# Layer-0 attention: the per-pair copy of V from the ring into `v_cur` moves from GpSimd to ScalarE

A Trainium2 kernel in raw Bass, reviewed for correctness before it was run.

## The reference

~~~python
import numpy as np
import jax
import jax.numpy as jnp
def _softmax(x, axis=-1):
    return jax.nn.softmax(x, axis=axis)
def _gelu(x):
    return jax.nn.gelu(x, approximate=True)
def _silu(x):
    return jax.nn.silu(x)
def _sigmoid(x):
    return jax.nn.sigmoid(x)
def _layernorm(x, axis=-1, eps=1e-05):
    m = jnp.mean(x, axis=axis, keepdims=True)
    v = jnp.var(x, axis=axis, keepdims=True)
    return (x - m) / jnp.sqrt(v + eps)
def _scatter_add(tgt, idx, src, axis=0):
    return tgt.at[idx].add(src)
def _segment_sum(src, seg, n):
    return jax.ops.segment_sum(src, seg, n)
kernel_name = 'mk_recurrent_d2_jaxref_r4_da5a5f'
def setup_inputs(seed: int=0):
    np.random.seed(seed)
    _w = jnp.asarray
    def _L0_attn_setup():
        import jax, jax.numpy as jnp
        import numpy as np
        HEADS = 16
        DIM_HEAD = 64
        B, T, C = (4, 512, 256)
        def apply_rope(x):
            d = x.shape[-1]
            seq_len = x.shape[1]
            inv_freq = 1.0 / 10000.0 ** (jnp.arange(0, d, 2, dtype=jnp.float32) / d)
            pos = jnp.arange(seq_len, dtype=jnp.float32)
            ang = pos[:, None] * inv_freq[None, :]
            sin = jnp.sin(ang)[None]
            cos = jnp.cos(ang)[None]
            x1, x2 = (x[..., 0::2], x[..., 1::2])
            rot = jnp.stack([x1 * cos - x2 * sin, x1 * sin + x2 * cos], axis=-1)
            return rot.reshape(x.shape)
        key = jax.random.key(seed)
        ks = jax.random.split(key, 6)
        inner = HEADS * DIM_HEAD
        w = 0.02
        return {'x': jax.random.normal(ks[0], (B, T, C), dtype=jnp.float32), 'Wq': jax.random.normal(ks[1], (C, inner), dtype=jnp.float32) * w, 'Wk': jax.random.normal(ks[2], (C, inner), dtype=jnp.float32) * w, 'Wv': jax.random.normal(ks[3], (C, inner), dtype=jnp.float32) * w, 'Wo': jax.random.normal(ks[4], (inner, C), dtype=jnp.float32) * w, 'bo': jnp.zeros((C,), dtype=jnp.float32)}
    _L0_attn_in = _L0_attn_setup()
    def _L0_ffn_setup():
        import jax, jax.numpy as jnp
        import numpy as np
        DIM = 256
        HIDDEN = 768
        SCALE = 1.0 / 127.0
        def _dequant(w_int, dtype):
            return w_int.astype(dtype) * jnp.asarray(SCALE, dtype)
        key = jax.random.key(seed)
        k_x, k_g, k_u, k_d = jax.random.split(key, 4)
        x = jax.random.normal(k_x, (4, 512, DIM), dtype=jnp.float32)
        w_gate = jax.random.randint(k_g, (HIDDEN, DIM), -127, 128, dtype=jnp.int32)
        w_up = jax.random.randint(k_u, (HIDDEN, DIM), -127, 128, dtype=jnp.int32)
        w_down = jax.random.randint(k_d, (DIM, HIDDEN), -127, 128, dtype=jnp.int32)
        return {'x': x, 'w_gate': w_gate, 'w_up': w_up, 'w_down': w_down}
    _L0_ffn_in = _L0_ffn_setup()
    def _L1_attn_setup():
        import jax, jax.numpy as jnp
        import numpy as np
        EMBED_DIM = 256
        NUM_HEADS = 16
        HEAD_DIM = EMBED_DIM // NUM_HEADS
        key = jax.random.key(seed)
        ks = jax.random.split(key, 9)
        s = 1.0 / np.sqrt(EMBED_DIM)
        mk = lambda k: jax.random.uniform(k, (EMBED_DIM, EMBED_DIM), jnp.float32, -s, s)
        bk = lambda k: jax.random.uniform(k, (EMBED_DIM,), jnp.float32, -s, s)
        return {'input_tensor': jax.random.normal(ks[0], (4, 512, EMBED_DIM), jnp.float32), 'wq': mk(ks[1]), 'bq': bk(ks[2]), 'wk': mk(ks[3]), 'bk_': bk(ks[4]), 'wv': mk(ks[5]), 'bv': bk(ks[6]), 'wo': mk(ks[7]), 'bo': bk(ks[8])}
    _L1_attn_in = _L1_attn_setup()
    def _L1_ffn_setup():
        import jax, jax.numpy as jnp
        import numpy as np
        D_MODEL = 256
        D_FF = 704
        N_EXPERTS = 8
        key = jax.random.key(seed)
        k_in, k1, k2, k3 = jax.random.split(key, 4)
        scale = 0.02
        inputs = jax.random.normal(k_in, (4, N_EXPERTS * 512, D_MODEL), dtype=jnp.float32)
        w1 = jax.random.normal(k1, (N_EXPERTS, D_MODEL, D_FF), dtype=jnp.float32) * scale
        w3 = jax.random.normal(k3, (N_EXPERTS, D_MODEL, D_FF), dtype=jnp.float32) * scale
        w2 = jax.random.normal(k2, (N_EXPERTS, D_FF, D_MODEL), dtype=jnp.float32) * scale
        return {'inputs': inputs, 'w1': w1, 'w3': w3, 'w2': w2}
    _L1_ffn_in = _L1_ffn_setup()
    _d = {'L0_attn_x': _L0_attn_in['x'], 'L0_attn_Wq': _L0_attn_in['Wq'], 'L0_attn_Wk': _L0_attn_in['Wk'], 'L0_attn_Wv': _L0_attn_in['Wv'], 'L0_attn_Wo': _L0_attn_in['Wo'], 'L0_attn_bo': _L0_attn_in['bo'], 'L0_ffn_w_gate': _L0_ffn_in['w_gate'], 'L0_ffn_w_up': _L0_ffn_in['w_up'], 'L0_ffn_w_down': _L0_ffn_in['w_down'], 'L1_attn_wq': _L1_attn_in['wq'], 'L1_attn_bq': _L1_attn_in['bq'], 'L1_attn_wk': _L1_attn_in['wk'], 'L1_attn_bk_': _L1_attn_in['bk_'], 'L1_attn_wv': _L1_attn_in['wv'], 'L1_attn_bv': _L1_attn_in['bv'], 'L1_attn_wo': _L1_attn_in['wo'], 'L1_attn_bo': _L1_attn_in['bo'], 'L1_ffn_w1': _L1_ffn_in['w1'], 'L1_ffn_w3': _L1_ffn_in['w3'], 'L1_ffn_w2': _L1_ffn_in['w2']}
    _x0 = _d['L0_attn_x']
    _d['L0_attn_x'] = jax.random.normal(jax.random.fold_in(jax.random.key(seed), 1), (8, 512, 256), dtype=_x0.dtype)
    del _x0
    return _d
def reference(L0_attn_x, L0_attn_Wq, L0_attn_Wk, L0_attn_Wv, L0_attn_Wo, L0_attn_bo, L0_ffn_w_gate, L0_ffn_w_up, L0_ffn_w_down, L1_attn_wq, L1_attn_bq, L1_attn_wk, L1_attn_bk_, L1_attn_wv, L1_attn_bv, L1_attn_wo, L1_attn_bo, L1_ffn_w1, L1_ffn_w3, L1_ffn_w2):
    def _L0_attn_ref(x, Wq, Wk, Wv, Wo, bo):
        import jax, jax.numpy as jnp
        import numpy as np
        HEADS = 16
        DIM_HEAD = 64
        B, T, C = (4, 512, 256)
        def apply_rope(x):
            d = x.shape[-1]
            seq_len = x.shape[1]
            inv_freq = 1.0 / 10000.0 ** (jnp.arange(0, d, 2, dtype=jnp.float32) / d)
            pos = jnp.arange(seq_len, dtype=jnp.float32)
            ang = pos[:, None] * inv_freq[None, :]
            sin = jnp.sin(ang)[None]
            cos = jnp.cos(ang)[None]
            x1, x2 = (x[..., 0::2], x[..., 1::2])
            rot = jnp.stack([x1 * cos - x2 * sin, x1 * sin + x2 * cos], axis=-1)
            return rot.reshape(x.shape)
        b, t, c = x.shape
        h, d = (HEADS, DIM_HEAD)
        scale = d ** (-0.5)
        def split_heads(z):
            return z.reshape(b, t, h, d).transpose(0, 2, 1, 3).reshape(b * h, t, d)
        q = split_heads(x @ Wq)
        k = split_heads(x @ Wk)
        v = split_heads(x @ Wv)
        q = apply_rope(q)
        k = apply_rope(k)
        sim = jnp.einsum('bid,bjd->bij', q, k) * scale
        causal = jnp.tril(jnp.ones((t, t), dtype=bool))
        sim = jnp.where(causal[None], sim, -jnp.inf)
        attn = jax.nn.softmax(sim, axis=-1)
        out = jnp.einsum('bij,bjd->bid', attn, v)
        out = out.reshape(b, h, t, d).transpose(0, 2, 1, 3).reshape(b, t, h * d)
        return out @ Wo + bo
    def _L0_ffn_ref(x, w_gate, w_up, w_down):
        import jax, jax.numpy as jnp
        import numpy as np
        DIM = 256
        HIDDEN = 768
        SCALE = 1.0 / 127.0
        def _dequant(w_int, dtype):
            return w_int.astype(dtype) * jnp.asarray(SCALE, dtype)
        wg = _dequant(w_gate, x.dtype)
        wu = _dequant(w_up, x.dtype)
        wd = _dequant(w_down, x.dtype)
        gate = jnp.einsum('bsd,hd->bsh', x, wg)
        up = jnp.einsum('bsd,hd->bsh', x, wu)
        h = jax.nn.silu(gate) * up
        return jnp.einsum('bsh,dh->bsd', h, wd)
    def _L1_attn_ref(input_tensor, wq, bq, wk, bk_, wv, bv, wo, bo):
        import jax, jax.numpy as jnp
        import numpy as np
        EMBED_DIM = 256
        NUM_HEADS = 16
        HEAD_DIM = EMBED_DIM // NUM_HEADS
        B, S, E = input_tensor.shape
        H, D = (NUM_HEADS, HEAD_DIM)
        q = input_tensor @ wq.T + bq
        k = input_tensor @ wk.T + bk_
        v = input_tensor @ wv.T + bv
        q = q.reshape(B, S, H, D).transpose(0, 2, 1, 3)
        k = k.reshape(B, S, H, D).transpose(0, 2, 1, 3)
        v = v.reshape(B, S, H, D).transpose(0, 2, 1, 3)
        scores = jnp.einsum('bhsd,bhtd->bhst', q, k) / jnp.sqrt(jnp.float32(D))
        attn = jax.nn.softmax(scores, axis=-1)
        out = jnp.einsum('bhst,bhtd->bhsd', attn, v)
        out = out.transpose(0, 2, 1, 3).reshape(B, S, E)
        return out @ wo.T + bo
    def _L1_ffn_ref(inputs, w1, w3, w2):
        import jax, jax.numpy as jnp
        import numpy as np
        D_MODEL = 256
        D_FF = 704
        N_EXPERTS = 8
        B, T, D = inputs.shape
        E = w1.shape[0]
        C = T // E
        x = inputs.reshape(B, E, C, D)
        gate = jnp.einsum('becd,edf->becf', x, w1)
        up = jnp.einsum('becd,edf->becf', x, w3)
        h = jax.nn.silu(gate) * up
        out = jnp.einsum('becf,efd->becd', h, w2)
        return out.reshape(B, T, D)
    x = L0_attn_x
    xn = _layernorm(x, axis=-1)
    s = _L0_attn_ref(xn, L0_attn_Wq, L0_attn_Wk, L0_attn_Wv, L0_attn_Wo, L0_attn_bo)
    g = _silu(_L0_ffn_ref(xn, L0_ffn_w_gate, L0_ffn_w_up, L0_ffn_w_down))
    x = x + s * g
    xn = _layernorm(x, axis=-1)
    s = _L1_attn_ref(xn, L1_attn_wq, L1_attn_bq, L1_attn_wk, L1_attn_bk_, L1_attn_wv, L1_attn_bv, L1_attn_wo, L1_attn_bo)
    g = _silu(_L1_ffn_ref(xn, L1_ffn_w1, L1_ffn_w3, L1_ffn_w2))
    x = x + s * g
    return x
_drawn_inputs = setup_inputs
def setup_inputs(seed=0):
    import zlib
    import numpy as np
    out = dict(_drawn_inputs(seed))
    spreads = {'L0_attn_bo': (0.0, 0.1)}
    factors = {'L1_attn_wq': 8.0,
     'L1_attn_bq': 8.0,
     'L1_attn_wk': 8.0,
     'L1_attn_wv': 8.0,
     'L1_attn_bv': 8.0,
     'L1_attn_wo': 8.0,
     'L1_attn_bo': 32.319,
     'L1_ffn_w1': 8.0,
     'L1_ffn_w3': 8.0,
     'L1_ffn_w2': 8.0,
     'L1_attn_bk_': 8.0}
    for name, (base, spread) in spreads.items():
        noise = np.random.default_rng([zlib.crc32(name.encode()), seed]).standard_normal(out[name].shape)
        drawn = base * np.exp(spread * noise) if base else spread * noise
        out[name] = jnp.asarray(drawn.astype(out[name].dtype))
    for name, factor in factors.items():
        out[name] = (out[name] * factor).astype(out[name].dtype)
    return out
~~~

## The kernel before

This version passed the check below.

Parts that the change does not touch are left out, as marked.

~~~python
from contextlib import ExitStack
import numpy as np
import concourse.bass as bass
from concourse import mybir
from concourse.alu_op_type import AluOpType as ALU
ACT = mybir.ActivationFunctionType
AXX = mybir.AxisListType.X
F32 = mybir.dt.float32
F32R = mybir.dt.float32r
BF16 = mybir.dt.bfloat16
I32 = mybir.dt.int32
P = 128
B, T, C = 8, 512, 256
NT = T // P
NC = C // P
EPS = 1e-5
H0, D0 = 16, 64
NP0 = H0 // 2
PC0 = 6 * D0
F0 = 768
NF0 = F0 // P
DEQ = 1.0 / 127.0
# ... lines 23 to 28 left out
CE = T // E1
SOFF = [0, 128, 384, 768]
PTOFF = [0, 512, 1024, 896]
NEG = -1.0e30
def rope_tables():
    inv = (np.float32(1.0) / np.float32(10000.0) ** (np.arange(0, D0, 2, dtype=np.float32) / np.float32(D0))).astype(np.float32)
    ang = (np.arange(T, dtype=np.float32)[:, None] * inv[None, :]).astype(np.float32).astype(np.float64)
    t = np.stack([np.cos(ang), np.sin(ang), -np.sin(ang)], 1).astype(np.float32)
    return np.ascontiguousarray(t.reshape(NT, P, 3, D0 // 2).transpose(1, 0, 2, 3))
class Names:
    pass
class Mem:
    def __init__(self, nc, ctx):
        self.nc, self.ctx = nc, ctx
    def sb(self, name, shape, dt=F32):
        return self.ctx.enter_context(self.nc.sbuf_tensor(name, shape, dt))
    def ps(self, name, shape, dt=F32):
        return self.ctx.enter_context(self.nc.psum_tensor(name, shape, dt))
    def sem(self, name):
        return self.ctx.enter_context(self.nc.semaphore(name))
# ... lines 49 to 66 left out
def load_layer0(nc, m, c, io):
# ... lines 68 to 75 left out
    c.rstd = m.sb("rstd", [P, B * NT])
    c.rope = m.sb("rope", [P, NT, 3, D0 // 2])
    c.bo = m.sb("bo", [P, C])
    with ExitStack() as ctx:
# ... lines 80 to 105 left out
        with nc.Block() as block:
# ... lines 107 to 121 left out
            def _(act):
                for i in range(NC):
                    act.wait_ge(wq_in[i], 16)
                    v = wq_raw[:, i, :].rearrange("p (h n) -> p h n", n=PC0)
                    o = c.wq_hi[:, i, :].rearrange("p (h n) -> p h n", n=PC0)
                    act.mul(o[:, :, 0:2 * D0], v[:, :, 0:2 * D0], 1.0 / 8.0).then_inc(hi_done, 1)
                    act.copy(o[:, :, 2 * D0:], v[:, :, 2 * D0:]).then_inc(hi_done, 1)
                act.wait_ge(wo_in, 16)
                act.copy(c.wo_hi[:], wo_raw[:]).then_inc(hi_done, 1)
# ... lines 131 to 141 left out
            def _(dve):
                dve.memset(eps[:], EPS).then_inc(eps_set, 1)
                for half in range(2):
# ... lines 145 to 148 left out
                    o = c.wq_lo[:, i, :].rearrange("p (h n) -> p h n", n=PC0)
                    dve.scalar_tensor_tensor(out=o[:, :, 0:2 * D0], in0=v[:, :, 0:2 * D0], scalar=1.0 / 8.0,
                                             in1=h[:, :, 0:2 * D0], op0=ALU.mult, op1=ALU.subtract).then_inc(lo_done, 1)
                    dve.tensor_tensor(o[:, :, 2 * D0:], v[:, :, 2 * D0:], h[:, :, 2 * D0:], ALU.subtract).then_inc(lo_done, 1)
                    dve.wait_ge(x_in[half], 16)
                    for i in range(B * NT // 2 * half, B * NT // 2 * (half + 1)):
                        dve.bn_stats(stats[:, i, :], xa[:, i, :]).then_inc(stats_done, 1)
                for i in range(B * NT):
                    dve.wait_ge(stats_done, i + 1)
                    dve.bn_aggr(aggr[:, i, :], stats[:, i, :]).then_inc(aggr_done, 1)
                dve.wait_ge(aggr_done, B * NT)
                dve.tensor_copy(c.mean[:], aggr[:, :, 0]).then_inc(rstd_done, 1)
                dve.wait_ge(hi_done, 2 * NC + 1)
                dve.tensor_tensor(c.wo_lo[:], wo_raw[:], c.wo_hi[:].bitcast(F32), ALU.subtract).then_inc(lo_done, 1)
                dve.wait_ge(dev_done, 1)
                dve.reciprocal(c.rstd[:], dev[:]).then_inc(rstd_done, 1)
                dve.wait_ge(rstd_done, 2)
                dve.wait_ge(lo_done, 2 * NC + 1)
def layer0(nc, m, c, io):
    with ExitStack() as ctx:
        t = Mem(nc, ctx)
        x = t.sb("x", [P, 2 * NT, C])
        xn = t.sb("xn", [P, NT, C])
        xt_hi = t.sb("xt_hi", [P, NC, T], F32R)
        xt_lo = t.sb("xt_lo", [P, NC, T], F32R)
        ho_hi = t.sb("ho_hi", [P, NP0, T], F32R)
        ho_lo = t.sb("ho_lo", [P, NP0, T], F32R)
        gate = t.sb("gate", [P, NT, C])
        ra = t.sb("ra", [P, 2, 4 * D0])
        rb = t.sb("rb", [P, 2, 4 * D0])
        qk = t.sb("qk", [P, NT, 4 * D0])
        qs = t.sb("qs", [P, 2, T], F32R)
        k1 = t.sb("k1", [P, 2, T], F32R)
        k2 = t.sb("k2", [P, 2, T], F32R)
        pr = t.sb("pr", [P, 2, 1280])
        sg, hid = (pr[:, h, 0:2 * T].rearrange("p (s t) -> p s t", s=2) for h in range(2))
        pt = t.sb("pt", [P, 2, 1280])
        v_ring = t.sb("v_ring", [P, 4 * NT, 2 * D0])
        v_cur = t.sb("v_cur", [P, NT, 2 * D0])
        one = t.sb("one", [P, 1, 1])
        nmax = t.sb("nmax", [P, 2, NT])
        rsum = t.sb("rsum", [P, 2, NT])
        rinv = t.sb("rinv", [P, 2, NT])
        so = t.sb("so", [P, 2, C])
        sc = t.ps("sc", [P, 3, 512])
        po = t.ps("po", [P, 512])
        w = t.ps("w", [P, 4, 512])
        x_loaded = t.sem("x_loaded")
        x1_stored = t.sem("x1_stored")
        x1_ready = t.sem("x1_ready")
        xn_ready = t.sem("xn_ready")
        xn_turned = t.sem("xn_turned")
        xt_hi_done = t.sem("xt_hi_done")
        xt_lo_done = t.sem("xt_lo_done")
        gate_up_done = t.sem("gate_up_done")
        silu_done = t.sem("silu_done")
        hid_done = t.sem("hid_done")
        hid_hi_done = t.sem("hid_hi_done")
        hid_lo_done = t.sem("hid_lo_done")
        down_done = t.sem("down_done")
        g_done = t.sem("g_done")
        proj_done = t.sem("proj_done")
        v_done = t.sem("v_done")
        v_cur_done = t.sem("v_cur_done")
        rope_mult = t.sem("rope_mult")
        rope_done = t.sem("rope_done")
        qk_turned = t.sem("qk_turned")
        stack_hi = t.sem("stack_hi")
        stack_lo = t.sem("stack_lo")
        stack_copied = t.sem("stack_copied")
        s_done = t.sem("s_done")
        max_done = t.sem("max_done")
        exp_done = t.sem("exp_done")
        rinv_done = t.sem("rinv_done")
        inverse_seen = t.sem("inverse_seen")
        weighing_seen = t.sem("weighing_seen")
        one_set = t.sem("one_set")
        scaled = t.sem("scaled")
        p_turned = t.sem("p_turned")
        pt_a_copied = t.sem("pt_a_copied")
        pt_b_copied = t.sem("pt_b_copied")
        av_done = t.sem("av_done")
        o_hi_done = t.sem("o_hi_done")
        o_lo_done = t.sem("o_lo_done")
        wo_done = t.sem("wo_done")
        so_done = t.sem("so_done")
        mul_done = t.sem("mul_done")
        stats1_done = t.sem("stats1_done")
        SLOT = (3, 0, 3, 0)
        FOUR = (3, 0, 1, 2)
        HALF = (slice(0, D0), slice(D0, 2 * D0))
        def score(i):
            return (0, 256 * i) if i < 2 else (i - 1, 0)
        x_dram = io.x.rearrange("b (t p) c -> p b t c", p=P)
        x1_dram = io.x1.rearrange("b (t p) c -> p b t c", p=P)
        with nc.Block() as block:
            @block.sync
            def _(sp):
                sp.dma_start(x[:, 0:NT, :], x_dram[:, 0]).then_inc(x_loaded, 16)
                with sp.Fori(0, B - 1) as b:
                    sp.wait_ge(x_loaded, 16 * b + 16)
                    sp.wait_ge(x1_stored, 16 * b + 16)
                    sp.wait_ge(stats1_done, NT * b + NT)
                    sp.dma_start(x[:, bass.ds((b + 1) % 2 * NT, NT), :], x_dram[:, bass.ds(b + 1, 1)].rearrange("p o t c -> p (o t) c")).then_inc(x_loaded, 16)
                    sp.wait_ge(x1_ready, NT * b + NT)
                    sp.dma_start(x1_dram[:, bass.ds(b, 1)].rearrange("p o t c -> p (o t) c"), x[:, bass.ds(b % 2 * NT, NT), :]).then_inc(x1_stored, 16)
                sp.wait_ge(x1_ready, NT * B)
                sp.wait_ge(x1_stored, 16 * B)
                sp.dma_start(x1_dram[:, B - 1], x[:, (B - 1) % 2 * NT:(B - 1) % 2 * NT + NT, :]).then_inc(x1_stored, 16)
                sp.wait_ge(x1_stored, 16 * B + 16)
            @block.tensor
            def _(pe):
# ... lines 261 to 293 left out
                def project(hp, i, bank):
                    cols = bass.ds(hp * PC0, PC0)
                    for k in range(NC):
                        xh, xl = (a[:, k, i * P:(i + 1) * P] for a in (xt_hi, xt_lo))
# ... lines 298 to 329 left out
                def weigh(n):
                    pe.wait_ge(pt_a_copied, 3 * n + 3)
                    pe.wait_ge(pt_b_copied, 3 * n + 3)
                    pe.wait_ge(v_cur_done, n + 1)
                    pe.wait_ge(o_lo_done, n + 1)
                    for kt in range(NT):
                        for h in range(2):
                            mm = pe.matmul(po[h * D0:(h + 1) * D0, kt * P:T], v_cur[:, kt, h * D0:(h + 1) * D0],
                                           pt[:, h, PTOFF[kt]:PTOFF[kt] + T - kt * P], start=(kt == 0), stop=(kt == NT - 1))
                    mm.then_inc(av_done, 1)
                def pair(b, hp, slot="project", turn=True, first=False):
                    n = b * NP0 + hp
# ... lines 342 to 455 left out
                with pe.Fori(0, B - 1) as b:
                    row(b)
                row(B - 1, last=True)
            @block.scalar
            def _(act):
                def exps(n, h):
                    for i in range(NT):
                        act.wait_ge(max_done, 8 * n + 4 * h + (2, 2, 3, 4)[i])
                        bank, at = score(i)
                        act.activation(pr[:, h, SOFF[i]:SOFF[i] + (i + 1) * P], sc[:, bank, at:at + (i + 1) * P], ACT.Exp,
                                       bias=nmax[:, h, i:i + 1], accum_out=rsum[:, h, i:i + 1]).then_inc(exp_done, 1)
                def turn_x(b):
                    for k in range(NC):
                        act.wait_ge(xn_turned, NC * b + k + 1)
                        act.copy(xt_hi[:, k, :], w[:, SLOT[k], :]).then_inc(xt_hi_done, 1)
                def take_v(n, hp, i, bank):
                    act.wait_ge(proj_done, NT * n + i + 1)
                    act.copy(v_ring[:, bass.ds(hp % 4 * NT + i, 1), :].rearrange("p o d -> p (o d)"), w[:, bank, 4 * D0:PC0]).then_inc(v_done, 1)
                def take_qk(n, h, banks=w):
                    own, other = HALF[h], HALF[1 - h]
                    act.wait_ge(qk_turned, 2 * n + 2)
                    if h == 1:
                        act.wait_ge(stack_lo, 4 * n + 1)
                    act.copy(qs[own, h, :], banks[own, 1, :]).then_inc(stack_hi, 1)
                    act.wait_ge(qk_turned, 2 * n + 3)
                    if h == 1:
                        act.wait_ge(stack_lo, 4 * n + 2)
                    act.copy(k1[own, h, :], banks[own, 2, :]).then_inc(stack_hi, 1)
                    act.copy(k2[other, h, :], banks[own, 2, :]).then_inc(stack_hi, 1)
                def copy_lo(n, h):
                    act.wait_ge(stack_lo, 4 * n + 2 * h + 2)
                    act.copy(k1[HALF[1 - h], h, :], k2[HALF[h], h, :].bitcast(F32)).then_inc(stack_copied, 1)
                def take_o(n, hp):
                    act.wait_ge(av_done, n + 2)
                    act.copy(ho_hi[:, bass.ds(hp, 1), :].rearrange("p o t -> p (o t)"), po[:, :]).then_inc(o_hi_done, 1)
                def take_p(n):
                    for turn, (bank, at, width) in enumerate(((3, 1024, 256), (1, 0, 512), (2, 512, 512))):
                        act.wait_ge(p_turned, 6 * n + turn + 1)
                        act.copy(pt[:, 0, at:at + width], w[:, bank, 0:width]).then_inc(pt_a_copied, 1)
                def pair(b, hp, slot="project", turn=True, first=False):
                    n = b * NP0 + hp
                    ahead = (n + 2, hp + 2) if slot == "project" else (n + 1, 0)
                    exps(n, 0)
                    if slot == "turn_x":
                        turn_x(b + 1)
                    elif slot:
                        for i in range(2):
                            take_v(*ahead, i, SLOT[i])
                    if turn:
                        take_qk(n + 1, 0)
                    if slot == "project" or slot == "next_row":
                        take_v(*ahead, 2, SLOT[2])
                    exps(n, 1)
                    if turn:
                        take_qk(n + 1, 1)
                    if slot == "project" or slot == "next_row":
                        take_v(*ahead, 3, SLOT[3])
                    if turn:
                        copy_lo(n + 1, 0)
                    if turn:
                        copy_lo(n + 1, 1)
                    if not first:
                        take_o(n - 1, hp - 1)
                    take_p(n)
                def row(b, last=False):
                    n = b * NP0
                    for f in range(NF0 + 1):
                        if f < NF0:
                            act.wait_ge(gate_up_done, 2 * NF0 * b + 2 * f + 1)
                            if f > 1:
                                act.wait_ge(hid_done, NF0 * b + f - 1)
                            act.activation(sg[:, f % 2, :], w[:, (3 + 2 * f) % 4, :], ACT.Silu, scale=DEQ).then_inc(silu_done, 1)
                        if f > 0:
                            act.wait_ge(hid_done, NF0 * b + f)
                            act.copy(ho_hi[:, f - 1, :], hid[:, (f - 1) % 2, :]).then_inc(hid_hi_done, 1)
                    take_qk(n, 0, sc)
                    for i in range(2):
                        take_v(n + 1, 1, i, FOUR[i])
                    take_qk(n, 1, sc)
                    for i in range(2, NT):
                        take_v(n + 1, 1, i, FOUR[i])
                    copy_lo(n, 0)
                    copy_lo(n, 1)
                    for i in range(NT):
                        act.wait_ge(down_done, NT * b + i + 1)
                        act.activation(gate[:, i, :], w[:, FOUR[i], 0:C], ACT.Silu, scale=DEQ).then_inc(g_done, 1)
                    pair(b, 0, first=True)
                    with act.Fori(1, NP0 - 2) as hp:
                        pair(b, hp)
                    pair(b, NP0 - 2, slot=None if last else "turn_x")
                    pair(b, NP0 - 1, slot=None if last else "next_row", turn=False)
                    take_o(b * NP0 + NP0 - 1, NP0 - 1)
                act.copy(nmax[:, 0, 0:1], c.ident[:, 0:1]).then_inc(exp_done, 4)
                turn_x(0)
                for i in range(NT):
                    take_v(0, 0, i, SLOT[i])
                with act.Fori(0, B - 1) as b:
                    row(b)
                row(B - 1, last=True)
            @block.vector
            def _(dve):
                def norm(b):
                    dve.wait_ge(x_loaded, 16 * b + 16)
                    for i in range(NT):
                        dve.tensor_scalar(xn[:, i, :], x[:, bass.ds(b % 2 * NT + i, 1), :].rearrange("p o c -> p (o c)"),
                                          c.mean[:, bass.ds(b * NT + i, 1)], c.rstd[:, bass.ds(b * NT + i, 1)],
                                          ALU.subtract, ALU.mult).then_inc(xn_ready, 1)
                def turn_x(b):
                    for k in range(NC):
# ... lines 565 to 579 left out
                def rope(n, i, bank):
                    dve.wait_ge(v_done, NT * n + i + 1)
                    dve.wait_ge(rope_done, NT * n + i)
                    src = w[:, bank, 0:4 * D0].rearrange("p (s e d) -> p s e d", s=4, e=2)
                    a = ra[:, i % 2, :].rearrange("p (s d) -> p s d", d=D0 // 2)
                    r = rb[:, i % 2, :].rearrange("p (s e d) -> p s e d", s=4, e=2)
                    dve.tensor_tensor(a, w[:, bank, 0:4 * D0].rearrange("p (s d) -> p s d", d=D0 // 2),
                                      c.rope[:, i, 0, :].unsqueeze(1).to_broadcast([P, 8, D0 // 2]), ALU.mult)
                    dve.tensor_tensor(r[:, :, 0, :], src[:, :, 1, :],
                                      c.rope[:, i, 2, :].unsqueeze(1).to_broadcast([P, 4, D0 // 2]), ALU.mult)
                    dve.tensor_tensor(r[:, :, 1, :], src[:, :, 0, :],
                                      c.rope[:, i, 1, :].unsqueeze(1).to_broadcast([P, 4, D0 // 2]), ALU.mult).then_inc(rope_mult, 1)
                def take_qk(n, h, banks=w):
                    own, other = HALF[h], HALF[1 - h]
# ... lines 594 to 597 left out
                def take_o(n, hp):
                    dve.wait_ge(o_hi_done, n + 1)
                    at = bass.ds(hp, 1)
                    dve.tensor_tensor(ho_lo[:, at, :].rearrange("p o t -> p (o t)"), po[:, :],
                                      ho_hi[:, at, :].bitcast(F32).rearrange("p o t -> p (o t)"), ALU.subtract).then_inc(o_lo_done, 1)
# ... lines 603 to 628 left out
                def stats(b, i):
                    dve.wait_ge(x1_ready, NT * b + NT)
                    dve.bn_stats(c.stats1[:, bass.ds(b * NT + i, 1), :].rearrange("p o s -> p (o s)"), x[:, bass.ds(b % 2 * NT + i, 1), :].rearrange("p o c -> p (o c)")).then_inc(stats1_done, 1)
                def row(b, first=False, last=False):
                    n = b * NP0
                    for f in range(NF0 + 1):
                        if f < NF0:
                            dve.wait_ge(silu_done, NF0 * b + f + 1)
                            dve.wait_ge(gate_up_done, 2 * NF0 * b + 2 * f + 2)
                            dve.scalar_tensor_tensor(out=hid[:, f % 2, :], in0=w[:, (4 + 2 * f) % 4, :], scalar=DEQ,
                                                     in1=sg[:, f % 2, :], op0=ALU.mult, op1=ALU.mult).then_inc(hid_done, 1)
                        if f > 0:
                            dve.wait_ge(hid_hi_done, NF0 * b + f)
# ... lines 642 to 650 left out
                    for i in range(2, NT):
                        rope(n + 1, i, FOUR[i])
                    pair(b, 0, first=True)
                    with dve.Fori(1, NP0 - 2) as hp:
                        pair(b, hp)
                    pair(b, NP0 - 2, slot=None if last else "turn_x")
                    pair(b, NP0 - 1, slot=None if last else "next_row", turn=False)
                    n = b * NP0 + NP0 - 1
                    take_p(n)
                    take_o(n, NP0 - 1)
                    for i in range(NT):
                        dve.wait_ge(wo_done, NT * b + i + 1)
                        if i > 1:
                            dve.wait_ge(mul_done, NT * b + i - 1)
                            dve.wait_ge(x1_ready, NT * b + i - 1)
                        dve.tensor_tensor(so[:, i % 2, :], w[:, FOUR[i], 0:C], c.bo[:], ALU.add).then_inc(so_done, 1)
                norm(0)
                turn_x(0)
                for i in range(NT):
                    rope(0, i, SLOT[i])
                row(0, first=True)
                with dve.Fori(1, B - 1) as b:
                    row(b)
                row(B - 1, last=True)
                for i in range(NT):
                    stats(B - 1, i)
                dve.wait_ge(stats1_done, NT * B + NT)
            @block.gpsimd
            def _(pool):
                def scale(n, h):
                    pool.wait_ge(rinv_done, 2 * n + h + 1)
                    pool.sem_inc(inverse_seen, 1)
                    for i in range(NT):
                        p = pr[:, h, SOFF[i]:SOFF[i] + (i + 1) * P]
                        pool.tensor_scalar(p, p, rinv[:, h, i:i + 1], 1.0, ALU.mult, ALU.mult).then_inc(scaled, 1)
                def pass_v(n, hp):
                    pool.wait_ge(av_done, n + 1)
                    pool.sem_inc(weighing_seen, 1)
                    v = v_ring[:, bass.ds(hp % 4 * NT, NT), :]
                    pool.tensor_tensor(v_cur[:], v, one[:].to_broadcast([P, NT, 2 * D0]), ALU.mult).then_inc(v_cur_done, 1)
                def rotate(n, i):
                    pool.wait_ge(rope_mult, NT * n + i + 1)
                    if i % 2 == 0:
                        pool.wait_ge(qk_turned, 2 * n + 1)
                    pool.tensor_tensor(qk[:, i, :], ra[:, i % 2, :], rb[:, i % 2, :], ALU.add).then_inc(rope_done, 1)
                def pair(b, hp, slot="project"):
                    n = b * NP0 + hp
                    ahead = n + 2 if slot == "project" else n + 1
                    projects = slot == "project" or slot == "next_row"
                    scale(n, 0)
                    if projects:
                        rotate(ahead, 0)
                        rotate(ahead, 1)
                    scale(n, 1)
                    pass_v(n, hp)
                    if projects:
                        rotate(ahead, 2)
                        rotate(ahead, 3)
                def row(b, last=False):
                    n = b * NP0
                    for i in range(NT):
                        rotate(n + 1, i)
                    pair(b, 0)
                    with pool.Fori(1, NP0 - 2) as hp:
                        pair(b, hp)
                    pair(b, NP0 - 2, slot=None if last else "turn_x")
                    pair(b, NP0 - 1, slot=None if last else "next_row")
                    for i in range(NT):
                        pool.wait_ge(so_done, NT * b + i + 5)
                        pool.wait_ge(g_done, NT * b + i + 1)
                        pool.tensor_tensor(so[:, i % 2, :], so[:, i % 2, :], gate[:, i, :], ALU.mult).then_inc(mul_done, 1)
                        pool.wait_ge(mul_done, NT * b + i + 1)
                        xi = x[:, bass.ds(b % 2 * NT + i, 1), :].rearrange("p o c -> p (o c)")
                        pool.tensor_tensor(xi, xi, so[:, i % 2, :], ALU.add).then_inc(x1_ready, 1)
                pool.memset(one[:], 1.0).then_inc(one_set, 1)
                pool.sem_inc(x1_stored, 16)
                pool.sem_inc(stats1_done, NT)
                pool.sem_inc(so_done, 4)
                pool.sem_inc(rope_done, 1)
                pool.sem_inc(qk_turned, 1)
                pool.sem_inc(av_done, 1)
                pool.sem_inc(o_lo_done, 1)
                for i in range(NT):
                    rotate(0, i)
                pool.wait_ge(one_set, 1)
                with pool.Fori(0, B - 1) as b:
                    row(b)
                row(B - 1, last=True)
def experts(nc, c, io):
    with ExitStack() as ctx:
        t = Mem(nc, ctx)
        r1, r3 = (t.sb(f"raw{n}", [P, NC, FP1]) for n in (1, 3))
        r2 = t.sb("raw2", [P, NF1, C])
        w1h, w1l, w3h, w3l = (t.sb(n, [P, 2, NC, FP1], F32R) for n in ("w1h", "w1l", "w3h", "w3l"))
        w2h, w2l = (t.sb(n, [P, 2, NF1, C], F32R) for n in ("w2h", "w2l"))
        hh, hl = (t.sb(n, [P, NF1, T], F32R) for n in ("hh", "hl"))
        sg_hid = t.sb("sg_hid", [P, 2, 2, T])
        sg, hid = sg_hid[:, 0], sg_hid[:, 1]
        rows = [h[:].bitcast(F32).rearrange("p f t -> p (f t)")[:, r * NT * C:(r + 1) * NT * C] for h in (hh, hl) for r in range(3)]
        rows += [sg_hid[:, r].rearrange("p s t -> p (s t)") for r in range(2)]
        xa = [r.rearrange("p (t c) -> p t c", c=C) for r in rows]
        xn = t.sb("xn1", [P, 2, NT, C])
        aggr = t.sb("aggr1", [P, B * NT, 2])
        dev = t.sb("dev1", [P, B * NT])
        rstd = t.sb("rstd1", [P, B * NT])
        shift = t.sb("shift1", [P, B * NT])
        eps = t.sb("eps1", [P, 1])
        go = t.sb("go", [P, NT, C])
        w = t.ps("wx", [P, 4, 512])
        dn = t.ps("dn", [P, 4, 512])
        x_in = [t.sem(f"x1_in{b}") for b in range(B)]
        eps_set = t.sem("eps_set1")
        aggr_done = t.sem("aggr_done1")
        dev_done = t.sem("dev_done1")
        rstd_done = t.sem("rstd_done1")
        xn_act = t.sem("xn_act1")
        xn_dve = t.sem("xn_dve1")
        xn_turned = t.sem("xn_turned1")
        xt_hi_done = t.sem("xt1_hi_done")
        xt_lo_done = t.sem("xt1_lo_done")
# ... lines 771 to 786 left out
        with nc.Block() as block:
            @block.sync
            def _(sp):
                def load(e):
                    one = bass.ds(e, 1)
                    full = (NF1 - 1) * P
                    sp.wait_ge(hi13, 2 * e)
                    sp.wait_ge(lo13, 2 * e)
                    sp.dma_start(r1[:, :, 0:F1], io.w1[one].rearrange("o (c p) f -> p (o c) f", p=P)).then_inc(w13_in, 16)
                    sp.dma_start(r3[:, :, 0:F1], io.w3[one].rearrange("o (c p) f -> p (o c) f", p=P)).then_inc(w13_in, 16)
                    sp.wait_ge(hi2, e)
                    sp.wait_ge(lo2, e)
                    sp.dma_start(r2[:, 0:NF1 - 1, :], io.w2[one, 0:full].rearrange("o (f p) n -> p (o f) n", p=P)).then_inc(w2_in, 16)
                    sp.dma_start(r2[0:FR1, NF1 - 1:NF1, :], io.w2[one, full:F1].rearrange("o p n -> p o n")).then_inc(w2_in, 16)
                def store(e):
                    for i in range(NT):
                        sp.wait_ge(g_done, NT * e + i + 1)
                        dst = io.gate1.rearrange("b (e k) c -> e b k c", e=E1)[bass.ds(e, 1), 2 * i:2 * i + 2]
                        sp.dma_start(dst.rearrange("o b k c -> (o b) k c"), go[:, i, :]).then_inc(g_stored, 16)
                for b in range(B):
# ... lines 807 to 892 left out
            def _(dve):
# ... lines 894 to 901 left out
                def ffn(e, u, last=False):
                    for f in range(NF1):
# ... lines 904 to 907 left out
                        dve.tensor_tensor(hid[:, f % 2, :], w[:, (2 * f + 1) % 4, :], sg[:, f % 2, :],
                                          ALU.mult).then_inc(hid_done, 1)
                        if f in (2, 4, 5) and not last:
                            split(e + 1, 1 - u, {2: 0, 4: 1, 5: 2}[f])
# ... lines 912 to 918 left out
                dve.scalar_tensor_tensor(out=shift[:], in0=aggr[:, :, 0], scalar=-1.0, in1=rstd[:],
                                         op0=ALU.mult, op1=ALU.mult).then_inc(rstd_done, 1)
                split(0, 0, 0)
                split(0, 0, 1)
# ... lines 923 to 928 left out
                for b in range(B):
# ... lines 930 to 932 left out
                    for i in range(NT // 2):
                        at = b * NT + i
                        dve.tensor_scalar(xn[:, b % 2, i, :], xa[b][:, i, :], aggr[:, at, 0:1], rstd[:, at:at + 1],
                                          ALU.subtract, ALU.mult).then_inc(xn_dve, 1)
                    if b > 0:
                        turned_lo(b - 1)
# ... lines 939 to 946 left out
            def _(pe):
                def tokens(xt, k, e):
                    return xt[:, k, :].rearrange("p (b e k) -> p b e k", b=B, e=E1)[:, :, bass.ds(e, 1), :].rearrange("p b o k -> p b (o k)")
                def ffn(e, u):
                    pe.wait_ge(hi13, 2 * e + 2)
# ... lines 952 to 995 left out
def attention1(nc, c, io):
    HG = H1 // NG1
    S3 = 3 * D1
    with ExitStack() as ctx:
# ... lines 1000 to 1054 left out
        vs_done = t.sem("a_vs_done")
        av_done = t.sem("a_av_done")
        ou_done = t.sem("a_ou_done")
        o_turned = t.sem("a_o_turned")
# ... lines 1059 to 1066 left out
        with nc.Block() as block:
            @block.sync
            def _(sp):
                def load_xs(b):
                    sp.dma_start(xs_hi[:].bitcast(F32), io.xt1_hi[:, :, bass.ds(b * T, T)]).then_inc(xs_in, 16)
                    sp.dma_start(xs_lo[:].bitcast(F32), io.xt1_lo[:, :, bass.ds(b * T, T)]).then_inc(xs_in, 16)
                def load_xg(b):
                    for dst, src in ((x1, io.x1), (g1, io.gate1)):
                        sp.dma_start(dst[:], src[bass.ds(b, 1)].rearrange("o (t p) c -> p (o t) c", p=P)).then_inc(xg_in, 16)
                def store(b):
                    sp.wait_ge(x_done, NT * b + NT + 2)
                    sp.dma_start(io.out[bass.ds(b, 1)].rearrange("o (t p) c -> p (o t) c", p=P), x1[:]).then_inc(x_stored, 16)
                    sp.wait_ge(x_stored, 16 * b + 16)
                load_xs(0)
# ... lines 1081 to 1094 left out
            def _(pool):
# ... lines 1096 to 1117 left out
                def finish(b):
                    for i in range(NT):
                        pool.wait_ge(so_done, NT * b + i + 1)
                        if i == 0:
                            pool.wait_ge(xg_in, 32 * b + 32)
                        pool.tensor_tensor(so[:, i % 2, :], so[:, i % 2, :], g1[:, i, :], ALU.mult).then_inc(mul_done, 1)
                        pool.wait_ge(mul_done, NT * b + i + 1)
                        pool.tensor_tensor(x1[:, i, :], x1[:, i, :], so[:, i % 2, :], ALU.add).then_inc(x_done, 1)
                def row(b, first=False, last=False):
                    for g in range(NG1):
                        if not (last and g > 0):
                            split_z(b + (g + 3) // NG1, (g + 3) % NG1)
                        if g == 2 and not first:
                            finish(b - 1)
                pool.sem_inc(x_done, 2)
                for g in range(3):
                    split_z(0, g)
# ... lines 1135 to 1140 left out
            def _(pe):
# ... lines 1142 to 1183 left out
                def weigh(q, g, kt, rows_done):
# ... lines 1185 to 1191 left out
                    if kt == NT - 1:
                        mm.then_inc(av_done, 1)
                def turn_n(q):
                    pe.wait_ge(sn_done, q + 1)
# ... lines 1196 to 1300 left out
            def _(dve):
# ... lines 1302 to 1317 left out
                def take_o(q, g):
# ... lines 1319 to 1322 left out
                    dve.tensor_tensor(on[:, :, g * HG * D1:(g + 1) * HG * D1].rearrange("p t (h d) -> p t h d", h=HG),
                                      v[:, :, :, 0:D1], inv[:].to_broadcast([P, NT, HG, D1]), ALU.mult).then_inc(on_done, 1)
                def take_proj(b, i):
                    for j, (at, width) in enumerate(((0, 2 * C), (2 * C, C))):
# ... lines 1327 to 1367 left out
                dve.wait_ge(bias_in, 32)
                dve.tensor_scalar(bqkv[:, 0:C], bqkv[:, 0:C], 0.25, None, ALU.mult).then_inc(bias_done, 1)
                dve.wait_ge(w_hi_done, 1)
                dve.scalar_tensor_tensor(out=wq_lo[:, :, 0:C], in0=wq_raw[:, :, 0:C], scalar=0.25,
                                         in1=wq_hi[:, :, 0:C].bitcast(F32), op0=ALU.mult, op1=ALU.subtract).then_inc(w_lo_done, 1)
                dve.wait_ge(w_hi_done, 2)
                dve.tensor_tensor(wq_lo[:, :, C:], wq_raw[:, :, C:], wq_hi[:, :, C:].bitcast(F32), ALU.subtract).then_inc(w_lo_done, 1)
# ... lines 1375 to 1400 left out
            def _(act):
# ... lines 1402 to 1424 left out
                def take_o(q):
                    act.wait_ge(av_done, q + 1)
                    act.wait_ge(o_turned, q)
                    act.copy(ou[:], po[:]).then_inc(ou_done, 1)
                def pass_v(b):
                    act.wait_ge(qn_done, 2 * NT * b + 2 * NT)
                    act.wait_ge(av_done, NG1 * b)
                    act.copy(vs[:, :, :, 0:D1], qn[:, :, 2 * C:].rearrange("p t (h d) -> p t h d", d=D1)).then_inc(vs_done, 1)
                def turn_on(b, k):
                    act.wait_ge(on_turned, NC * b + k + 1)
                    act.copy(ot_hi[:, k, :], w[:, k, :]).then_inc(ot_hi_done, 1)
                def group(b, g, first=False, last=False):
# ... lines 1437 to 1439 left out
                    for h in range(HG):
                        if h == 0 and g == 1 and not first:
                            pass_v(b)
                        if h == HG - 1 and more3:
                            split_z(b + (g + 3) // NG1, (g + 3) % NG1)
# ... lines 1445 to 1467 left out
                split_z(0, 2)
                pass_v(0)
                for g in range(NG1):
                    group(0, g, first=True)
# ... lines 1472 to 1494 left out
def kernel(**inputs):
    import concourse.bacc as bacc
    from concourse.bass_utils import run_bass_kernel_spmd
    a = {k: np.asarray(v) for k, v in inputs.items()}
    wq, wk = (a[n].reshape(C, NP0, 2, D0 // 2, 2).transpose(0, 1, 2, 4, 3).reshape(C, NP0, 2 * D0)
              for n in ("L0_attn_Wq", "L0_attn_Wk"))
    wv = a["L0_attn_Wv"].reshape(C, NP0, 2 * D0)
    arrays = {
        "x": a["L0_attn_x"],
# ... lines 1504 to 1521 left out
    aps = {k: nc.dram_tensor(k, v.shape, mybir.dt.from_np(v.dtype), kind="ExternalInput").ap() for k, v in arrays.items()}
    (io.x, io.wqkv0, io.wo0, io.bo0, io.wg0, io.wu0, io.wd0, io.rope, io.wqkv1, io.bqkv1, io.wo1, io.bo1,
     io.w1, io.w3, io.w2) = aps.values()
    io.x1 = nc.dram_tensor("x1_scratch", (B, T, C), F32, kind="Internal").ap()
    io.gate1 = nc.dram_tensor("gate1_scratch", (B, T, C), F32, kind="Internal").ap()
    io.xt1_hi = nc.dram_tensor("xt1_hi_scratch", (P, NC, B * T), F32, kind="Internal").ap()
    io.xt1_lo = nc.dram_tensor("xt1_lo_scratch", (P, NC, B * T), F32, kind="Internal").ap()
    io.out = nc.dram_tensor("out_dram", (B, T, C), F32, kind="ExternalOutput").ap()
# ... lines 1530 to 1533 left out
~~~

## The change

Each head pair needs its V block in `v_cur` at a fixed address before the weighing matmuls. GpSimd used to make that copy as a multiply by a ones tile. The change gives it to ScalarE as a plain copy, placed between `take_o(n - 1)` and `take_p(n)`, guarded by `av_done` and `v_done`. In `pair`, GpSimd is then left with scaling and rotation only, and the ones tile and its two helper semaphores go away.

~~~diff
--- before.py
+++ after.py
@@ -184,9 +184,8 @@
         sg, hid = (pr[:, h, 0:2 * T].rearrange("p (s t) -> p s t", s=2) for h in range(2))
         pt = t.sb("pt", [P, 2, 1280])
         v_ring = t.sb("v_ring", [P, 4 * NT, 2 * D0])
         v_cur = t.sb("v_cur", [P, NT, 2 * D0])
-        one = t.sb("one", [P, 1, 1])
         nmax = t.sb("nmax", [P, 2, NT])
         rsum = t.sb("rsum", [P, 2, NT])
         rinv = t.sb("rinv", [P, 2, NT])
         so = t.sb("so", [P, 2, C])
@@ -220,10 +219,8 @@
         max_done = t.sem("max_done")
         exp_done = t.sem("exp_done")
         rinv_done = t.sem("rinv_done")
         inverse_seen = t.sem("inverse_seen")
-        weighing_seen = t.sem("weighing_seen")
-        one_set = t.sem("one_set")
         scaled = t.sem("scaled")
         p_turned = t.sem("p_turned")
         pt_a_copied = t.sem("pt_a_copied")
         pt_b_copied = t.sem("pt_b_copied")
@@ -487,8 +484,12 @@
                     act.copy(k1[HALF[1 - h], h, :], k2[HALF[h], h, :].bitcast(F32)).then_inc(stack_copied, 1)
                 def take_o(n, hp):
                     act.wait_ge(av_done, n + 2)
                     act.copy(ho_hi[:, bass.ds(hp, 1), :].rearrange("p o t -> p (o t)"), po[:, :]).then_inc(o_hi_done, 1)
+                def pass_v(n, hp):
+                    act.wait_ge(av_done, n + 1)
+                    act.wait_ge(v_done, NT * n + NT)
+                    act.copy(v_cur[:], v_ring[:, bass.ds(hp % 4 * NT, NT), :]).then_inc(v_cur_done, 1)
                 def take_p(n):
                     for turn, (bank, at, width) in enumerate(((3, 1024, 256), (1, 0, 512), (2, 512, 512))):
                         act.wait_ge(p_turned, 6 * n + turn + 1)
                         act.copy(pt[:, 0, at:at + width], w[:, bank, 0:width]).then_inc(pt_a_copied, 1)
@@ -515,8 +516,9 @@
                     if turn:
                         copy_lo(n + 1, 1)
                     if not first:
                         take_o(n - 1, hp - 1)
+                    pass_v(n, hp)
                     take_p(n)
                 def row(b, last=False):
                     n = b * NP0
                     for f in range(NF0 + 1):
@@ -682,13 +684,8 @@
                     pool.sem_inc(inverse_seen, 1)
                     for i in range(NT):
                         p = pr[:, h, SOFF[i]:SOFF[i] + (i + 1) * P]
                         pool.tensor_scalar(p, p, rinv[:, h, i:i + 1], 1.0, ALU.mult, ALU.mult).then_inc(scaled, 1)
-                def pass_v(n, hp):
-                    pool.wait_ge(av_done, n + 1)
-                    pool.sem_inc(weighing_seen, 1)
-                    v = v_ring[:, bass.ds(hp % 4 * NT, NT), :]
-                    pool.tensor_tensor(v_cur[:], v, one[:].to_broadcast([P, NT, 2 * D0]), ALU.mult).then_inc(v_cur_done, 1)
                 def rotate(n, i):
                     pool.wait_ge(rope_mult, NT * n + i + 1)
                     if i % 2 == 0:
                         pool.wait_ge(qk_turned, 2 * n + 1)
@@ -701,9 +698,8 @@
                     if projects:
                         rotate(ahead, 0)
                         rotate(ahead, 1)
                     scale(n, 1)
-                    pass_v(n, hp)
                     if projects:
                         rotate(ahead, 2)
                         rotate(ahead, 3)
                 def row(b, last=False):
@@ -721,9 +717,8 @@
                         pool.tensor_tensor(so[:, i % 2, :], so[:, i % 2, :], gate[:, i, :], ALU.mult).then_inc(mul_done, 1)
                         pool.wait_ge(mul_done, NT * b + i + 1)
                         xi = x[:, bass.ds(b % 2 * NT + i, 1), :].rearrange("p o c -> p (o c)")
                         pool.tensor_tensor(xi, xi, so[:, i % 2, :], ALU.add).then_inc(x1_ready, 1)
-                pool.memset(one[:], 1.0).then_inc(one_set, 1)
                 pool.sem_inc(x1_stored, 16)
                 pool.sem_inc(stats1_done, NT)
                 pool.sem_inc(so_done, 4)
                 pool.sem_inc(rope_done, 1)
@@ -731,9 +726,8 @@
                 pool.sem_inc(av_done, 1)
                 pool.sem_inc(o_lo_done, 1)
                 for i in range(NT):
                     rotate(0, i)
-                pool.wait_ge(one_set, 1)
                 with pool.Fori(0, B - 1) as b:
                     row(b)
                 row(B - 1, last=True)
 def experts(nc, c, io):
~~~

## The check

The check is the build for the chip, then a run in the instruction-level simulator with its race detector on. The run must end, and the outputs must be finite and agree with the reference within bounds. The ways it can end:

A. it passes
B. a data race: two accesses to the same memory (SBUF, PSUM or DRAM) that nothing orders, a PSUM bank conflict among them
C. a semaphore race: a wait that different increments can meet, or an increment or clear that is not ordered with a wait and can change what the wait sees
D. deadlock or hang: instructions wait on each other for ever, whether the build finds the cycle, the simulator stops, or the run times out
E. NaN or inf turns up in an output or on the way
F. wrong values: finite, but they differ from the reference by more than the check allows
G. a read of memory that was never written or still holds another tile's data, or an access out of bounds
H. the build refuses the kernel: no space, an operand or instruction that the hardware rules do not allow, or a check of the builder such as low-precision accumulation
I. the chip stops the program with an error

## The review, before the run

**`v_cur`, write after read.** The only writer is now ScalarE's `pass_v(n)`. The reader is PE's `weigh`, whose last matmul increments `av_done`. GpSimd seeds `av_done` with 1, so after `weigh(m)` it holds m+2. `act.wait_ge(av_done, n + 1)` therefore means `weigh(n-1)` has finished, and the single buffer is free. Safe.

**`v_cur`, read after write.** `weigh(n)` waits `pe.wait_ge(v_cur_done, n + 1)`, and ScalarE gives one increment per pair. `pass_v` stands outside every `if` in `pair`. It runs 8 times in each of 8 rows, including the pairs with `slot=None` and `turn=False`, so 64 increments match 64 weighings. Safe.

**`v_ring`, read after write on one engine.** ScalarE writes the slot in `take_v` and now reads it back, and program order alone would not be enough. The code waits `act.wait_ge(v_done, NT * n + NT)`. Blocks are taken in the order n = 0, 1, 2, …: before the loop for 0, at row start for n0+1, in pairs 0 to 5 for n0+2 to n0+7, and in pair 7 for the next row. So 4n+4 increments cover exactly blocks 0 to n. All come from ScalarE, all are issued before `pass_v(n)`, and later ones cannot falsify a count.

**`v_ring`, write after read.** Slot hp % 4 is rewritten by `take_v(n+4)`, issued in pair n+2, in pair 7 when that block is the next row's pair 0, or at the next row's start when that block is its pair 1. The write waits on `proj_done`. It also follows `pass_v(n)` in ScalarE's own stream, after `take_o(n)`, which has waited for `weigh(n)` and hence for `v_cur_done`. Since NP0 = 8 is a multiple of 4, slots stay consistent across rows.

**Deadlock.** `take_o(n - 1, hp - 1)`, the line just before, already waits `av_done` ≥ n+1, so `pass_v(n)` adds no new cross-engine wait for hp > 0. For hp = 0, the previous row ended with `take_o` on its last pair, which waited for the same value. For n = 0 the value 1 comes from `pool.sem_inc(av_done, 1)`, issued before any `rotate`. On PE's side, `weigh(n)` already needed `pt_a_copied` ≥ 3n+3 from `take_p(n)`, which comes after `pass_v(n)` on ScalarE. No new cycle can form.

**Semaphore ordering.** `av_done` is incremented by GpSimd once and by PE. PE's first increment needs `v_cur_done` ≥ 1, which needs ScalarE's wait for `av_done` ≥ 1. Only the seed can meet that wait. The `o_lo_done` seed is still tied down by `weigh(0)`, which must see it before DVE can add to it. The other seeds precede the first `rotate` and its `rope_done`.

**Order lost on GpSimd.** GpSimd no longer waits for `weigh(n-1)`.
- `rotate` guards `qk` with `qk_turned` and `ra`/`rb` with `rope_mult`.
- `scale(n+1, 0)` waits `rinv_done`, which needs exponentials issued after `take_p(n)`.
- The row end waits `so_done` and `g_done`.
- Neither path used the removed wait. PE also loses sight of GpSimd through `v_cur_done`, but the transposes of P before `weigh(n)` must already depend on the scaling.

**Operands and numerics.** Both sides are `[P, NT, 2 * D0]` fp32, and ScalarE already writes the ring with dynamic slices of the same kind. Multiplying by 1.0 and copying give the same values. All four tiles of the slot are written before the read. No PSUM is touched.

**Removed names.** `one`, `one_set` and `weighing_seen` have no remaining use in the visible code; `weighing_seen` was only ever incremented. A use in an omitted part would stop the build.

**Least trust:** the same-engine hand-over from `take_v` to `pass_v` through `v_ring`, together with any ordering the omitted PE and DVE code took from GpSimd's old wait. The count 4n+4 closes the first, and no path was found for the second.

A 91%, B 3%, C 2%, D 1%, E 0.3%, F 0.7%, G 0.5%, H 1.2%, I 0.3%.

Forecast: A.

## The result

The version passed the check.

## Which parts matter

Each of these was run through the same check:

- the change without its part at lines 491 to 519 (from `def take_p(n):`) of the kernel before: deadlocked ("DeadlockException: Deadlock detected! / simulate(): machine quiescent with 5 timeline(s) still parked — deadlock: /   core 0 I-10378: parked on SemWait { wait: SyncWait { sync_type: semaphore, id: 120, ant_name: Some("x1_ready"), wait_mode: sem_ge_reg, wait_value: None, wait_reg: Some("SP_tmp_258") }, receive_overhead_ns: 0 }")

## Why

The change passes because the moved copy keeps all three orderings around `v_cur` and `v_ring`, and, apart from the seed wait at n = 0, it adds no wait on another engine that ScalarE had not already met.

**Count of `v_cur_done`.** In `weigh`, PE waits `pe.wait_ge(v_cur_done, n + 1)`. ScalarE's `pass_v(n, hp)` is now the only source of that count. It stands in `pair` at the level of `take_p(n)`, outside `if not first`, `if turn` and the `slot` branches. It therefore runs 8 times in each of 8 rows, 64 increments for 64 weighings.

The run with a part left out decides how much rests on this. That part holds both the definition and the call of ScalarE's `pass_v`, while GpSimd's copy is still removed. Nothing then increments `v_cur_done`, and the machine deadlocked.

The tool text prints only SP's wait, on `x1_ready` with the value in a register. That matches `sp.wait_ge(x1_ready, NT * b + NT)` inside `sp.Fori`. SP stands at the far end of the chain. In code order:
- PE stops in `weigh(0)`, with no holder left to raise the count.
- The weighing and its `av_done` therefore never come.
- DVE's row end waits on `wo_done` from PE, and GpSimd's row end waits on `so_done` from DVE.
- GpSimd's `x1_ready` increments follow that wait, so SP stays parked in its first trip.

This chain is read from the code; the tool names only its last link. The same slip on a smaller scale, `pass_v` indented under `if not first`, would lose one count per row and should stop PE the same way (not run).

**Overwriting `v_cur`.** `act.wait_ge(av_done, n + 1)` counts the seed from GpSimd plus `weigh(0)` to `weigh(n-1)`. The buffer is free when the copy starts. For n > 0 a `take_o` earlier in ScalarE's stream has already waited for the same value, so the order does not rest on this wait alone (not run without it).

**Reading `v_ring`.** `act.wait_ge(v_done, NT * n + NT)` covers blocks 0 to n, four increments each. All come from ScalarE in block order, so a later block cannot stand in for an earlier one. Without it, the order would rest on program order and on the longer path from `v_done` through DVE's `rope`, GpSimd's `rotate` and the transposes to `take_qk`, whose PE side is not shown (not run).

**Rewriting a ring slot.** Block n+4 takes the same slot. For n+4 at local pairs 2 to 7 it is written in pair n+2. Before that, in pair n+1, or at the row's end when n is its last pair, `take_o(n)` waits `av_done` ≥ n+2. That needs `weigh(n)`, which needs the completed `pass_v(n)`. The blocks for the next row's pairs 0 and 1 are written later still.

**Position on ScalarE.** `take_o(n - 1, hp - 1)` just before waits for the same `av_done` value. At hp = 0 the previous row's last `take_o` did, and at n = 0 the seed meets it. Hence the copy introduces no new cross-engine wait beyond the one for that seed.

**Values.** Source and destination are fp32 of the same shape, and a copy replaces a multiply by 1.0.

The evidence does not settle whether the `v_done` wait is needed for the check, whether other positions in `pair` would work, or whether the change is faster.

## On a chip

The pass shows correct order and values in the simulator; no chip run and no timing is shown. On a chip the copy from `v_ring` rests on `v_done` being attached to the copies in `take_v`: the Trainium skill's PSUM page says an engine-attached increment fires when the instruction completes. Whether ScalarE has spare time for the extra copy is open, since nothing shown measures it.

## The review in hindsight

The forecast of A was right. The deciding step was the count: `pass_v` "stands outside every `if` in `pair`", so 64 increments meet 64 weighings. The run without ScalarE's `pass_v` deadlocked, which fits `v_cur_done` being a count that PE cannot do without.

The second strong step was comparing the new wait with the line before it. The review saw that `take_o(n - 1, hp - 1)` already waits for the same value of `av_done`, and it treated hp = 0 and n = 0 separately instead of assuming them. It also followed what GpSimd lost with the old wait, and not only what ScalarE gained.

Two of the points that rested on lines left out are these: that the P transposes depend on the scaling, and that no other use of the removed names remains. The review marked the second as open, and the pass closed it. The pass raises no objection to the first. No real flaw appears.

## What to carry to other kernels

When a copy moves to another engine, recount its completion semaphore over every branch and loop trip: here the consumer deadlocked once the new producer was left out. Then redo the three orderings for the new engine: destination free, source written, source slot not yet reused. Where the new engine also wrote the source, keep a wait on those writes' completion; the Trainium skill's VectorE page reports stale same-engine reads when no semaphore stands between two consecutive operations. Compare each new wait with those already met in that engine's stream, since a wait for a value already reached, on a semaphore that only rises, does not block. Check separately that nothing ahead of the moved copy in that stream waits for the copy's own consumer.
